# Layer-0 further rounds gathered into one pass at the last body, on the PE and DVE streams

A Trainium2 kernel in raw Bass, reviewed for correctness before it was run.

## The reference

~~~python
import numpy as np
import jax
import jax.numpy as jnp
def _softmax(x, axis=-1):
    return jax.nn.softmax(x, axis=axis)
def _gelu(x):
    return jax.nn.gelu(x, approximate=True)
def _silu(x):
    return jax.nn.silu(x)
def _sigmoid(x):
    return jax.nn.sigmoid(x)
def _layernorm(x, axis=-1, eps=1e-05):
    m = jnp.mean(x, axis=axis, keepdims=True)
    v = jnp.var(x, axis=axis, keepdims=True)
    return (x - m) / jnp.sqrt(v + eps)
def _scatter_add(tgt, idx, src, axis=0):
    return tgt.at[idx].add(src)
def _segment_sum(src, seg, n):
    return jax.ops.segment_sum(src, seg, n)
kernel_name = 'mk_gnn_preln_d2_gnn_r8_0fe3b5'
def setup_inputs(seed: int=0):
    np.random.seed(seed)
    _w = jnp.asarray
    def _rec_inputs():
        import jax
        import jax.numpy as jnp
        _gk = jax.random.key(seed)
        x = -0.0005121 + 1.001 * jax.random.normal(jax.random.fold_in(_gk, 1), (6250, 64), jnp.float32)
        src = jax.random.randint(jax.random.fold_in(_gk, 2), (200000,), 0, 6250, jnp.int32)
        dst = jnp.minimum((6250 * jax.random.uniform(jax.random.fold_in(_gk, 3), (200000,)) ** 2.0).astype(jnp.int32), 49999)
        _o = jnp.argsort(dst, stable=True)
        src = src[_o]
        dst = dst[_o]
        edge_attr_64 = -2.25437e-05 + 0.999858 * jax.random.normal(jax.random.fold_in(_gk, 12), (200000, 64), jnp.float32)
        edge_weight = jax.random.uniform(jax.random.fold_in(_gk, 13), (200000,), jnp.float32, 0.0, 1)
        return (x, src, dst, edge_attr_64, edge_weight)
    x, src, dst, edge_attr_64, edge_weight = _rec_inputs()
    def _L0_gnn_setup():
        import jax, jax.numpy as jnp
        import numpy as np
        N_NODES = 6250
        N_EDGES = 100000
        D_IN = 64
        D_OUT = 64
        key = jax.random.key(seed)
        k_x, k_src, k_dst, k_w, k_b = jax.random.split(key, 5)
        x = jax.random.normal(k_x, (N_NODES, D_IN), dtype=jnp.float32)
        edge_src = jax.random.randint(k_src, (N_EDGES,), 0, N_NODES, dtype=jnp.int64)
        edge_dst = jax.random.randint(k_dst, (N_EDGES,), 0, N_NODES, dtype=jnp.int64)
        edge_w = jnp.ones((N_EDGES,), dtype=jnp.float32)
        W = jax.random.normal(k_w, (D_IN, D_OUT), dtype=jnp.float32) * (1.0 / np.sqrt(D_IN))
        b = jax.random.normal(k_b, (D_OUT,), dtype=jnp.float32) * 0.01
        return {'x': x, 'edge_src': edge_src, 'edge_dst': edge_dst, 'edge_w': edge_w, 'W': W, 'b': b}
    _L0_gnn_all = _L0_gnn_setup()
    _L0_gnn_in = {k: v for k, v in _L0_gnn_all.items() if k in ('W', 'b')}
    del _L0_gnn_all
    def _L1_gnn_setup():
        import jax, jax.numpy as jnp
        import numpy as np
        N_NODES = 12500
        N_EDGES = 125000
        D_NODE = 64
        D_EDGE = 64
        key = jax.random.key(seed)
        ks = jax.random.split(key, 8)
        node_features = jax.random.normal(ks[0], (N_NODES, D_NODE), dtype=jnp.float32)
        edge_features = jax.random.normal(ks[1], (N_EDGES, D_EDGE), dtype=jnp.float32)
        src = jax.random.randint(ks[2], (N_EDGES,), 0, N_NODES)
        tgt = jax.random.randint(ks[3], (N_EDGES,), 0, N_NODES)
        fan_msg = D_NODE + D_EDGE
        W_msg = jax.random.uniform(ks[4], (fan_msg, D_NODE), dtype=jnp.float32, minval=-1.0 / np.sqrt(fan_msg), maxval=1.0 / np.sqrt(fan_msg))
        b_msg = jnp.zeros((D_NODE,), dtype=jnp.float32)
        W_upd = jax.random.uniform(ks[5], (D_NODE, D_NODE), dtype=jnp.float32, minval=-1.0 / np.sqrt(D_NODE), maxval=1.0 / np.sqrt(D_NODE))
        b_upd = jnp.zeros((D_NODE,), dtype=jnp.float32)
        eps = jnp.zeros((1,), dtype=jnp.float32)
        return {'node_features': node_features, 'edge_features': edge_features, 'W_msg': W_msg, 'b_msg': b_msg, 'W_upd': W_upd, 'b_upd': b_upd, 'eps': eps, 'src': src, 'tgt': tgt}
    _L1_gnn_all = _L1_gnn_setup()
    _L1_gnn_in = {k: v for k, v in _L1_gnn_all.items() if k in ('W_msg', 'b_msg', 'W_upd', 'b_upd', 'eps')}
    del _L1_gnn_all
    return {'x': x, 'src': src, 'dst': dst, 'edge_attr_64': edge_attr_64, 'edge_weight': edge_weight, 'L0_gnn_W': _L0_gnn_in['W'], 'L0_gnn_b': _L0_gnn_in['b'], 'L1_gnn_W_msg': _L1_gnn_in['W_msg'], 'L1_gnn_b_msg': _L1_gnn_in['b_msg'], 'L1_gnn_W_upd': _L1_gnn_in['W_upd'], 'L1_gnn_b_upd': _L1_gnn_in['b_upd'], 'L1_gnn_eps': _L1_gnn_in['eps']}
def reference(x, src, dst, edge_attr_64, edge_weight, L0_gnn_W, L0_gnn_b, L1_gnn_W_msg, L1_gnn_b_msg, L1_gnn_W_upd, L1_gnn_b_upd, L1_gnn_eps):
    import jax
    import jax.numpy as jnp
    def _L0_gnn_ref(x, edge_src, edge_dst, edge_w, W, b):
        import jax, jax.numpy as jnp
        import numpy as np
        N_NODES = 6250
        N_EDGES = 100000
        D_IN = 64
        D_OUT = 64
        h = x @ W + b
        msgs = edge_w[:, None] * h[edge_src]
        agg = jax.ops.segment_sum(msgs, edge_dst, num_segments=N_NODES)
        deg = jax.ops.segment_sum(edge_w, edge_dst, num_segments=N_NODES)
        agg = agg / (deg[:, None] + 1e-06)
        return jax.nn.relu(agg)
    def _L1_gnn_ref(node_features, edge_features, W_msg, b_msg, W_upd, b_upd, eps, src, tgt):
        import jax, jax.numpy as jnp
        import numpy as np
        N_NODES = 12500
        N_EDGES = 125000
        D_NODE = 64
        D_EDGE = 64
        src_feats = node_features[src]
        msg_in = jnp.concatenate([src_feats, edge_features], axis=-1)
        messages = jax.nn.gelu(msg_in @ W_msg + b_msg)
        agg = jax.ops.segment_sum(messages, tgt, num_segments=node_features.shape[0])
        h = (1.0 + eps) * node_features + agg
        out = jax.nn.gelu(h @ W_upd + b_upd)
        return out
    h = jnp.maximum(_layernorm(x, axis=-1), 0.0)
    x = x + _L0_gnn_ref(h, src, dst, edge_weight, L0_gnn_W, L0_gnn_b)
    h = jnp.maximum(_layernorm(x, axis=-1), 0.0)
    x = x + _L1_gnn_ref(h, edge_attr_64, L1_gnn_W_msg, L1_gnn_b_msg, L1_gnn_W_upd, L1_gnn_b_upd, L1_gnn_eps, src, dst)
    return x
_drawn_inputs = setup_inputs
def setup_inputs(seed=0):
    import zlib
    import numpy as np
    out = dict(_drawn_inputs(seed))
    spreads = {'L1_gnn_b_msg': (0.0, 0.1), 'L1_gnn_b_upd': (0.0, 0.382)}
    factors = {'edge_weight': 3.58, 'L0_gnn_b': 8.0}
    for name, (base, spread) in spreads.items():
        noise = np.random.default_rng([zlib.crc32(name.encode()), seed]).standard_normal(out[name].shape)
        drawn = base * np.exp(spread * noise) if base else spread * noise
        out[name] = jnp.asarray(drawn.astype(out[name].dtype))
    for name, factor in factors.items():
        out[name] = (out[name] * factor).astype(out[name].dtype)
    return out
~~~

## The kernel before

This version passed the check below.

Parts that the change does not touch are left out, as marked.

~~~python
import concourse.bass as bass
from concourse import mybir
from contextlib import ExitStack
from dataclasses import dataclass
@dataclass(frozen=True)
class Zone:
    index: int
    first: int
    end: int
    JA: int
    WT: int
    WP: int
    tiles_before: int
    gathers_before: int
    slots: int
    J: int
    @property
    def JH(self):
        return self.J - self.JA
    @property
    def tiles(self):
        return self.slots * self.JA
# ... lines 23 to 53 left out
):
# ... lines 55 to 61 left out
    ALU = mybir.AluOpType
    ACT = mybir.ActivationFunctionType
    AX = mybir.AxisListType
    N, D = x.shape
    E = src.shape[0]
    P = 128
    NB = -(-N // P)
    FULL = N // P
    TAIL = N - FULL * P
    KB = 7
    UNITS = NB // KB
    assert UNITS * KB == NB and FULL == NB - 1 and TAIL > 0
    KD = KB * D
    J = 8
    G = P * J
    SLOTS = 4
    NG = -(-E // G)
    NG = -(-NG // SLOTS) * SLOTS
    BODIES = NG // SLOTS
    LAST = NG - 1
    assert (NG - 1) * G < E <= NG * G
    TWICE = NG * G - E
    assert TWICE % J == 0
    WIN = 72
    MAXW = -(-N // WIN)
    DA = D + 1
    HALF = (P, NG - P)
    ROWS2 = (HALF[1] - 1) // 16 * 16
    LN_EPS = 1e-5
    DEG_EPS = 1e-6
    KH = 2
    KW = -(-NB // KH)
    BANKS1 = 4
    ZONES, STRETCHES = [], []
    for bodies, ja, wt, wp in ((16, 5, 5, 1), (BODIES - 16, 4, 10, 2)):
        before = ZONES[-1] if ZONES else None
        ZONES.append(Zone(len(ZONES), before.end if before else 0, (before.end if before else 0) + bodies, ja, wt, wp,
                          before.tile(before.end) if before else 0, before.gathered(before.end) if before else 0,
                          SLOTS, J))
    assert ZONES[-1].end == BODIES
    JA = max(z.JA for z in ZONES)
    JH = max(z.JH for z in ZONES)
    RING = max(z.ring for z in ZONES)
    TILES = max(z.tiles for z in ZONES)
    COLS = max(z.cols for z in ZONES)
    GCOLS = max(z.group_cols for z in ZONES)
    RCOLS = max(z.ring * KW * z.WT for z in ZONES)
    HCOLS = max(z.ring * (KH * P + KW * z.WT) for z in ZONES)
    SCOLS = max(KH * P + z.WP * KW * z.WT for z in ZONES)
    assert all(KH * KW * z.WT <= 512 and z.tiles % BANKS1 == 0 and z.cols <= 512 and z.group_cols <= P
               and z.first * SLOTS % 32 == 0 for z in ZONES) and KH * P <= 256 and JA * P <= TWICE
    def zone_of(b):
        return next((z for z in ZONES if z.first <= b < z.end), None)
    for b in range(BODIES):
        zones = tuple(zone_of(b + i) for i in range(3))
        if STRETCHES and STRETCHES[-1][2] == zones:
# ... lines 118 to 120 left out
    KA = KB
    NA = UNITS
    SPAN = KA * P
    PICKS = 2
    J0 = J - PICKS
    GATHERED = ZONES[-1].gathered(BODIES)
    BANKS = (3, 5)
    BANKS = (3, 5)
    SPLIT = 2
    ROUND_STEPS = 10 + TILES
    h0_table = nc.dram_tensor("h0_table", (N, D), fp32, kind="Internal").ap()
    p1_table = nc.dram_tensor("p1_table", (N, D), fp32, kind="Internal").ap()
    keys = nc.dram_tensor("keys", (KB, NG, PICKS * P), i16, kind="Internal").ap()
    least = nc.dram_tensor("least", (JA, NG), fp32, kind="Internal").ap()
    QB = (KB + 1) // 2
    BANK = 512
    assert QB * P == BANK and KB * DA <= BANK
    CONSTS = 7
    ctx = ExitStack()
    with ctx:
        def sb(name, shape, dt=fp32):
            return ctx.enter_context(nc.sbuf_tensor(name, shape, dt))
        def sem(name):
            return ctx.enter_context(nc.semaphore(name))
# ... lines 145 to 157 left out
        with nc.sbuf_tensor("adj", [P, KH * KW, COLS], fp32) as adj:
            for z in ZONES:
                kind = fp32 if z.WP == 1 else f32r
                with nc.sbuf_tensor(f"hot_p{z.index}", [P, z.ring, KH * P], kind) as hot_p[z.index], \
                        nc.sbuf_tensor(f"hot_c{z.index}", [P, z.ring, KW * z.WT], kind) as hot_hi[z.index]:
# ... lines 163 to 173 left out
        early = adj[:, :, :].rearrange("p k c -> p (k c)")
        iota_i = early[:, 0:KH * P].bitcast(i32)
        key = early[:, KH * P:KH * P + 2 * PICKS * P].rearrange("p (i t e) -> p i t e", i=2, t=PICKS)
        calc = early[:, KH * P + 2 * PICKS * P:KH * P + 3 * PICKS * P].bitcast(i32).rearrange(
            "p (t e) -> p t e", t=PICKS)
        lo_rows = early[:, KH * P + 3 * PICKS * P:KH * P + 3 * PICKS * P + NG]
        iota_p = sb("iota_p", [P, KH * P])
        iota_c = sb("iota_c", [P, KH * P])
        eye2 = sb("eye2", [P, D])
        ones_col = sb("ones_col", [P, 1])
        place_i = sb("place_i", [P, len(ZONES)], i32)
        place = sb("place", [P, len(ZONES)])
        tile_lo = sb("tile_lo", [P, 2, JA])
        tile_hi = sb("tile_hi", [P, 2, JA])
        tile_i = sb("tile_i", [P, 2, 1], i32)
        rel_tab = sb("rel_tab", [P, JA, NG], i16)
        a_tab = sb("a_tab", [P, JA, NG], i16)
        adj_tab = sb("adj_tab", [P, NG, 4, JA])
        row_r = sb("row_r", [1, 3, BODIES])
        row_g = sb("row_g", [1, NG])
        row_b = sb("row_b", [1, BODIES, 2], i32)
        slow_at = sb("slow_at", [1, SLOTS, JA], i32)
        node_i = sb("node_i", [P, 1], i32)
        with nc.sbuf_tensor("src_raw", [P, 2, G], i32) as src_raw, nc.sbuf_tensor("dst_raw", [P, 2, G], i32) as dst_raw:
            pass
        for z in ZONES:
            if z.WP == 2:
                with nc.sbuf_tensor(f"hot_lo{z.index}", [P, z.ring, KW * z.WT], f32r) as hot_lo[z.index]:
                    pass
        hot_rest = sb("hot_rest", [P, RCOLS])
        for z in ZONES:
            kind = fp32 if z.WP == 1 else f32r
            with nc.sbuf_tensor(f"slow_p{z.index}", [P, KH * P], kind) as slow_p[z.index], \
                    nc.sbuf_tensor(f"slow_hi{z.index}", [P, KW * z.WT], kind) as slow_hi[z.index]:
                if z.WP == 2:
                    with nc.sbuf_tensor(f"slow_lo{z.index}", [P, KW * z.WT], kind) as slow_lo[z.index]:
                        pass
        slow_rest = sb("slow_rest", [P, SCOLS])
        scal = sb("scal", [P, SLOTS, 4, JA])
        wd_all = sb("wd", [P, 2, COLS])
# ... lines 214 to 234 left out
        stat = sb("stat", [P, 2, 5])
        stat_i = sb("stat_i", [P, 2, 1], i32)
        row_f = sb("row_f", [1, 3, NG])
        minus_row = sb("minus_row", [1, NG])
        base_bc = sb("base_bc", [P, NG])
        row_i = sb("row_i", [1, NG, 4], i32)
        x_sb = sb("x_sb", [P, NB, D])
        h_sb = sb("h_sb", [P, NB, D])
# ... lines 243 to 248 left out
        sums_sb = sb("sums_sb", [P, N + WIN])
        idx = sb("idx", [P, SLOTS, J], i32)
        rows = sb("rows", [P, SLOTS, J, DA])
        ea = sb("ea", [P, SLOTS, J * D])
# ... lines 253 to 270 left out
        ps = ctx.enter_context(nc.psum_tensor("ps", [P, 8, 512], fp32))
# ... lines 272 to 362 left out
        s_done = sem("group1_summed")
        s_passed = sem("waits_passed")
        s_et = sem("edge_attr_transposed")
        s_etc = sem("edge_attr_T_copied")
# ... lines 367 to 382 left out
        def _(sp):
# ... lines 384 to 434 left out
            for z in ZONES:
                for j in range(z.JA):
                    sp.dma_start(lo_rows[j * z.WT:(j + 1) * z.WT, z.groups],
                                 least[j:j + 1, z.groups].to_broadcast(
                                     [z.WT, (z.end - z.first) * SLOTS])).then_inc(s_leastr, 16)
            for half in range(2):
                r = HALF[half]
# ... lines 442 to 477 left out
            for s in range(SLOTS):
                sp.wait_ge(s_et, (BODIES - 2) * SLOTS + s + 1)
                load_ea((BODIES - 1) * SLOTS + s, s)
                next_bc(BODIES - 2, s + 3)
# ... lines 482 to 529 left out
        def _(act):
# ... lines 531 to 553 left out
            def high(u):
                nc.scalar.copy(parts[:, 0, :, u, :], unit(h_sb, u)).then_inc(s_hi, 1)
            def take(first, to, done):
                for half in range(2):
                    r = HALF[half]
                    act.wait_ge(s_tr, first + half + 1)
                    for m in range(2):
                        last = nc.scalar.copy(
# ... lines 562 to 590 left out
            def copy_block(z, b, t):
                act.wait_ge(s_block, z.tile(b) + (t + 1 + RING))
                nc.scalar.copy(adj[:, :, t * z.WT:(t + 1) * z.WT], psA[t % BANKS1][:, 0:KH * KW * z.WT].rearrange(
                    "p (k w) -> p k w", w=z.WT)).then_inc(s_adj, 1)
            def copy_blocks(z, b, s, more):
                for j in range(z.JA):
                    copy_block(z, b, s * z.JA + j)
                if more:
                    act.wait_ge(s_tile, z.tile(b) + s * z.JA)
                    copy_scal(b * SLOTS + (s + 3), (s + 3) % SLOTS)
            def copy_sums(z, b):
                act.wait_ge(s_sumT, b + 1)
                nc.scalar.copy(xs[:, 0:z.cols], psX[:, 0:z.cols]).then_inc(s_sumTc, 1)
            def hot(layer, b, s):
                act.wait_ge(s_dw[layer], b * SLOTS + (s + 1))
# ... lines 606 to 624 left out
            def next_dw(z, b, s):
                act.wait_ge(s_done, b * SLOTS + (s + 1))
                copy_dw(0, b * SLOTS + s, s % SLOTS, z)
            def first(b, here, ahead, further):
                for s in range(2):
                    weigh(here, b, s, (b + 1) * SLOTS + s if ahead else s)
# ... lines 631 to 690 left out
            def message(b, s):
                act.wait_ge(s_et, b * SLOTS + (s + 1))
                nc.scalar.copy(eT[:, :], psT[:, :]).then_inc(s_etc, 1)
                hot(1, b, s)
                act.wait_ge(s_used[s], b + (1 + BODIES + 1))
                nc.scalar.activation(msgs[s], pre[:, s % 2, :], ACT.Gelu_apprx_tanh).then_inc(s_msg, 1)
            act.wait_ge(s_tabw[1], (UNITS + 1) * 16)
            act.wait_ge(s_parts, UNITS)
            with act.Fori(0, BODIES - 1) as b:
                for s in range(SLOTS):
                    message(b, s)
# ... lines 702 to 704 left out
            for s in range(SLOTS):
                message(BODIES - 1, s)
                if s < 2:
                    act.wait_ge(s_done, 2 * NG - SLOTS + s + 3)
# ... lines 709 to 713 left out
        def _(pe):
# ... lines 715 to 767 left out
            def blocks_of(z, b, s):
                for j in range(z.JA):
                    t = s * z.JA + j
                    pe.wait_ge(s_tile, z.tile(b) + (t + 1))
                    pe.wait_ge(s_adj, z.tile(b) + (t + 1))
                    block_product(z, psA[t % BANKS1], hot_p[z.index][:, t % z.ring, :], hot_c(z, t % z.ring)).then_inc(
                        s_block, 1)
            def adjacency_sums(z, b):
                pe.wait_ge(s_adj, z.tile(b) + (z.tiles + BANKS1))
                pe.wait_ge(s_sumTc, b + 1)
                for n in range(NB):
                    h = n % 2 * D
                    last = nc.tensor.matmul(psX[h:h + D, 0:z.cols], h_sb[:, n, :], adj[:, n, 0:z.cols],
                                            start=(n < 2), stop=(n >= NB - 2))
                last.then_inc(s_sumT, 1)
            def sums_back(z, b):
                pe.wait_ge(s_sumTc, b + 2)
                pe.wait_ge(s_wd, b + 1)
                pe.wait_ge(s_sumc, b + 1)
                n = z.group_cols
                for s in range(SLOTS):
                    nc.tensor.matmul(psY[0:n, s, 0:D], xs[:, s * n:(s + 1) * n], eye2[:, :], start=True, stop=True)
                    last = nc.tensor.matmul(psY[0:n, s, D:DA], wd[z.index][:, 1, s, :, :].rearrange("p j w -> p (j w)"),
                                            ones_col[:, :], start=True, stop=True)
                last.then_inc(s_sum, 1)
            def further_rounds(z, b, more):
                with pe.If((more & (1 << SLOTS)) > 0):
                    count = pe.value_load(row_b[0:1, bass.ds(b, 1), 0], min_val=1, max_val=N)
                    before = pe.value_load(row_b[0:1, bass.ds(b, 1), 1], min_val=0, max_val=N * BODIES)
                    pe.wait_ge(s_sumTc, b + 2)
                    pe.sem_inc(s_passed, 1)
                    with pe.Fori(0, count) as i:
                        k = (before + i) * (TILES + 1)
                        for t in range(z.tiles):
                            pe.wait_ge(s_st, k + (t + 1))
                            block_product(z, psX, slow_p[z.index][:, :], slow_c(z)).then_inc(s_sp, 1)
                        pe.wait_ge(s_st, k + (TILES + 1))
                        nc.tensor.matmul(psX[D:DA, 0:z.cols], ones_col[:, :],
                                         slow_wd[z.index][:, 1, :, :, :].rearrange("p s j w -> p (s j w)"),
                                         start=True, stop=True)
                        for n in range(NB):
                            last = nc.tensor.matmul(psX[0:D, 0:z.cols], h_sb[:, n, :], adj[:, n, 0:z.cols],
                                                    start=(n == 0), stop=(n == NB - 1))
                        last.then_inc(s_sp, 1 + TILES - z.tiles)
            def product(layer, s, lhs, width, sets, done, z=None):
                n = J if layer else z.JH + 1
                hot = hots[s] if layer else hots1[s]
                for j in range(n):
                    at = j % sets * width
# ... lines 817 to 819 left out
            def window(layer, b, s, lhs, width, sets, z=None):
                pe.wait_ge(s_oh[layer], b * SLOTS + (s + 1))
                pe.wait_ge(s_acc[layer], b * SLOTS + (s + 1))
                product(layer, s, lhs, width, sets, s_win, z)
            def more_flags(b):
                return pe.value_load(row_i[0:1, bass.ds(b * SLOTS, 1), 3], min_val=0, max_val=2 ** (SLOTS + 1) - 1)
            def more_windows(layer, b, s, lhs, width, sets, more, z=None):
                g = b * SLOTS + s
                with pe.If((more & (1 << s)) > 0):
                    count = pe.value_load(row_i[0:1, bass.ds(g, 1), 1], min_val=1, max_val=MAXW)
                    before = pe.value_load(row_i[0:1, bass.ds(g, 1), 2], min_val=0, max_val=MAXW * NG)
                    with pe.Fori(0, count - 1) as i:
                        pe.wait_ge(s_more_oh[layer], before + i + 1)
                        product(layer, s, lhs, width, sets, s_more_win, z)
            idle = ident[:, :].bitcast(bf16)
            IDLE = 192
            def busy(n):
                for _ in range(n):
                    nc.tensor.matmul(psG, idle[:, 0:P], idle[:, 0:IDLE], start=True, stop=True)
            pe.wait_ge(s_dwt, 4)
            for s in range(SLOTS):
                blocks_of(ZONES[0], 0, s)
            adjacency_sums(ZONES[0], 0)
            def first(b, here, ahead, further):
                more = more_flags(b)
                further_rounds(here, b, more)
                if ahead:
                    blocks_of(ahead, b + 1, 0)
                sums_back(here, b)
                for s in range(1, SLOTS, 2):
                    if s > 1 and ahead:
                        blocks_of(ahead, b + 1, s - 1)
                    if ahead:
                        blocks_of(ahead, b + 1, s)
                    if s == 1:
                        pe.wait_ge(s_sumc, b + 2)
                    for r in (s - 1, s):
                        if not ahead and r == SLOTS - 1:
                            busy(28)
                        pe.wait_ge(s_used[r], b + 2)
                        window(0, b, r, lambda j, r=r: wrows[r][:, j, :], DA, 1, here)
                    for r in (s - 1, s):
                        more_windows(0, b, r, lambda j, r=r: wrows[r][:, j, :], DA, 1, more, here)
                if ahead:
                    adjacency_sums(ahead, b + 1)
            for start, end, zones in STRETCHES:
                if end - start > 1:
                    with nc.Fori(start, end, engines=(mybir.EngineType.PE,), hint_back_edge=True) as b:
                        first(b, *zones)
                else:
                    first(start, *zones)
            pe.wait_ge(s_done, NG + SLOTS)
            pe.wait_ge(s_acc[0], NG + 2)
# ... lines 873 to 915 left out
            def edge_product(b, s, shift):
                g = b * SLOTS + (s + shift)
                pe.wait_ge(s_etc, g + 1)
                if shift:
                    pe.wait_ge(s_used[s], b + (1 + BODIES + 1))
                for q in range(J // 2):
                    last = nc.tensor.matmul(psM[:, q * P:(q + 1) * P], eT[:, q * P:(q + 1) * P],
# ... lines 923 to 928 left out
            def second(b, last_body):
                for s in range(SLOTS):
                    if not (last_body and s == SLOTS - 1):
                        edge_transpose(b, s, 1)
                        picks(b, s + 1)
# ... lines 934 to 937 left out
                    if s % 2:
                        pe.wait_ge(s_msg, b * SLOTS + (s + 1 + 2))
                        for r in (s - 1, s):
                            window(1, b, r, lambda j, r=r: msgs[r][:, j * D:(j + 1) * D], D, 2)
                    if not last_group:
                        edge_product(b, s, 1)
                    if s == 0:
                        more = more_flags(b)
                    if s % 2:
                        for r in (s - 1, s):
                            more_windows(1, b, r, lambda j, r=r: msgs[r][:, j * D:(j + 1) * D], D, 2, more)
            with pe.Fori(0, BODIES - 1) as b:
                second(b, False)
            second(BODIES - 1, True)
            pe.wait_ge(s_done, 2 * NG + SLOTS)
            pe.wait_ge(s_acc[1], NG + 2)
# ... lines 954 to 959 left out
        def _(dve):
# ... lines 961 to 985 left out
            def variance(layer, u):
                dve.wait_ge(s_sq[layer], u + 1)
                nc.vector.tensor_reduce(m(1, u), sq[:, u % 2, :, :], AX.X, ALU.add).then_inc(s_var[layer], 1)
            def normed(layer, u):
                dve.wait_ge(s_std[layer], u + 1)
                step(nc.vector.reciprocal(m(3, u), m(2, u)))
                nc.vector.scalar_tensor_tensor(out=unit(h_sb, u), in0=unit(h_sb, u), scalar=0.0,
                                               in1=mb(3, u), op0=ALU.max, op1=ALU.mult).then_inc(s_h[layer], 1)
            def low(u):
                dve.wait_ge(s_hi, u + 1)
# ... lines 996 to 1034 left out
            for half in range(2):
                r = HALF[half]
                nc.vector.tensor_reduce(stat[0:r, half, 0:1], dst_f[0:r, half, :], AX.X, ALU.min)
                meta(nc.vector.tensor_reduce(stat[0:r, half, 1:2], dst_f[0:r, half, :], AX.X, ALU.max))
                meta(nc.vector.tensor_tensor(stat[0:r, half, 2:3], stat[0:r, half, 1:2], stat[0:r, half, 0:1],
                                             ALU.subtract))
# ... lines 1041 to 1047 left out
                v = dst_f[0:r, half, 0:JA * P].rearrange("r (j p) -> r j p", j=JA)
                nc.vector.tensor_reduce(tile_lo[0:r, half, :], v, AX.X, ALU.min).then_inc(s_least, 1)
                meta(nc.vector.tensor_reduce(tile_hi[0:r, half, :], v, AX.X, ALU.max))
                dve.wait_ge(s_least, half + 1)
                meta(nc.vector.tensor_tensor(tile_hi[0:r, half, :], tile_hi[0:r, half, :], tile_lo[0:r, half, :],
                                             ALU.subtract))
                for z in ZONES:
                    own = slice(max(z.first * SLOTS - half * P, 0), min(z.end * SLOTS - half * P, r))
                    if own.start >= own.stop:
                        continue
                    meta(nc.vector.tensor_reduce(tile_i[own, half, :], tile_hi[own, half, 0:z.JA], AX.X, ALU.max))
                    share = -(-8192 // z.WT)
                    assert all(0 <= (n * share >> 13) - n // z.WT <= (n > 1000) for n in range(N))
# ... lines 1061 to 1073 left out
            meta(nc.vector.tensor_copy(row_i[:, :, 0:3].rearrange("a g q -> a q g"), row_f[:, :, :]))
            meta(nc.vector.tensor_scalar(row_f[:, 2, :], row_f[:, 1, :], 1.0, None, ALU.is_gt))
            bits = row_f[:, 2, :].rearrange("a (b s) -> a b s", s=SLOTS)
            for s in reversed(range(SLOTS - 1)):
                meta(nc.vector.scalar_tensor_tensor(out=bits[:, :, s], in0=bits[:, :, s + 1], scalar=2.0,
                                                    in1=bits[:, :, s], op0=ALU.mult, op1=ALU.add))
            meta(nc.vector.tensor_copy(row_g[:, :], psC[:, 0:NG]))
            meta(nc.vector.tensor_reduce(row_r[:, 0, :], row_g[:, :].rearrange("a (b s) -> a b s", s=SLOTS),
                                         AX.X, ALU.max))
            meta(nc.vector.tensor_tensor_scan(row_r[:, 1, :], row_r[:, 0, :], minus_row[:, 0:BODIES], 0.0,
                                              ALU.add, ALU.add))
            meta(nc.vector.tensor_scalar_add(row_r[:, 0, :], row_r[:, 0, :], -1.0))
            meta(nc.vector.tensor_tensor(row_r[:, 1, :], row_r[:, 1, :], row_r[:, 0, :], ALU.subtract))
            meta(nc.vector.tensor_copy(row_b[:, :, :].rearrange("a b q -> a q b"), row_r[:, 0:2, :]))
            meta(nc.vector.tensor_scalar(row_r[:, 2, :], row_r[:, 0, :], 0.0, None, ALU.is_gt))
            meta(nc.vector.scalar_tensor_tensor(out=bits[:, :, 0], in0=row_r[:, 2, :], scalar=float(2 ** SLOTS),
                                                in1=bits[:, :, 0], op0=ALU.mult, op1=ALU.add))
            meta(nc.vector.tensor_copy(row_i[:, :, 3], row_f[:, 2, :]))
            dve.wait_ge(s_base_ps, 1)
            meta(nc.vector.tensor_copy(base_bc[:, :], psS[:, 0:NG]))
            dve.wait_ge(s_dwt, 2)
            dve.wait_ge(s_leastr, 16 * (1 + sum(z.JA for z in ZONES)))
            meta(nc.vector.tensor_tensor(rel_tab[:, :, :], dst_tab[:, 0:JA, :], lo_bc[:, :, :], ALU.subtract))
            meta(nc.vector.tensor_copy(lo_row[:, :, :], lo_bc[0:1, :, :]))
            meta(nc.vector.memset(rel_tab[:, :, LAST:NG], -20000))
            meta(nc.vector.tensor_tensor(dst_tab[:, 0:J, :], dst_tab[:, 0:J, :],
                                         base_bc[:, :].unsqueeze(1).to_broadcast([P, J, NG]), ALU.subtract))
            meta(nc.vector.memset(dst_tab[:, 0:TWICE // P, LAST:NG], -20000))
            meta(nc.vector.memset(dst_tab[0:TWICE % P, TWICE // P:TWICE // P + 1, LAST:NG], -20000))
            meta(nc.vector.memset(dst_tab[:, J, :], -20000))
            for z in ZONES:
                n = z.group_cols
                meta(nc.vector.scalar_tensor_tensor(out=dst_tab[0:n, J, z.groups], in0=lo_rows[0:n, z.groups],
                                                    scalar=place[0:n, z.index:z.index + 1],
                                                    in1=base_bc[0:n, z.groups], op0=ALU.add, op1=ALU.subtract))
            meta(nc.vector.tensor_copy(high_i[:, :, :], src_tab[:, 0:JA, :]))
            meta(nc.vector.tensor_scalar(high_i[:, :, :], high_i[:, :, :], 7, None, ALU.logical_shift_right))
# ... lines 1111 to 1151 left out
            def build(z, b, s):
                dve.wait_ge(s_scal, b * SLOTS + (s + 1))
                for j in range(z.JA):
                    t = s * z.JA + j
                    if not (isinstance(b, int) and b == z.first):
                        dve.wait_ge(s_block, z.tile(b) + (t + 1 + RING - z.ring))
# ... lines 1158 to 1187 left out
            def picked_rows(b, q):
                g = b * SLOTS + q
                bank = BANKS[q % 2]
                dve.wait_ge(s_picked, g + 1)
                dve.wait_ge(s_used[q % SLOTS], b + (BODIES + q // SLOTS + 1))
                dve.wait_ge(s_prow, g + 1)
                of = mask[:, bass.ds(g, 1), :, :].rearrange("p g t a -> p (g t) a")
# ... lines 1195 to 1198 left out
                nc.vector.tensor_reduce(rows[:, q % SLOTS, J0:J, 0:D],
                                        sel[:, :, :, :].rearrange("p t a d -> p t d a"),
                                        AX.X, ALU.add).then_inc(s_prow, 1)
            def more_flags(b):
                return dve.value_load(row_i[0:1, bass.ds(b * SLOTS, 1), 3], min_val=0, max_val=2 ** (SLOTS + 1) - 1)
            def base_of(b, s):
                return dve.value_load(row_i[0:1, bass.ds(b * SLOTS + s, 1), 0], min_val=0, max_val=N - 1)
            def sums(layer, b, s, width, base, more, z=None):
                g = b * SLOTS + s
                par = s % 2
# ... lines 1209 to 1211 left out
                nc.vector.tensor_tensor(to, to, psW[par][0:width, :], ALU.add).then_inc(s_acc[layer], 1)
                with dve.If((more & (1 << s)) > 0):
                    count = dve.value_load(row_i[0:1, bass.ds(g, 1), 1], min_val=1, max_val=MAXW)
                    before = dve.value_load(row_i[0:1, bass.ds(g, 1), 2], min_val=0, max_val=MAXW * NG)
                    dve.wait_ge(s_acc[layer], b * SLOTS + (s + 3))
                    dve.sem_inc(s_passed, 1)
                    with dve.Fori(0, count - 1) as i:
                        k = before + i + 1
                        n = J if layer else z.JH + 1
                        nc.vector.tensor_scalar_add(dw[:, s, 0, 0:n], dw[:, s, 0, 0:n],
                                                    -float(WIN)).then_inc(s_more_dw[layer], 1)
                        dve.wait_ge(s_more_dw[layer], k)
                        onehots(layer, s, s_more_oh[layer], z)
                        dve.wait_ge(s_more_win[layer], k)
                        at_node = nc.s_assert_within(base + i * WIN + WIN, 0, N - 1, skip_runtime_bounds_check_because=(
                            "a group has just enough windows to reach its greatest target, which is below N"))
                        to = sums_sb[0:width, bass.ds(at_node, WIN)]
                        nc.vector.tensor_tensor(to, to, psW[par][0:width, :], ALU.add).then_inc(s_more_acc[layer], 1)
                        dve.wait_ge(s_more_acc[layer], k)
                nc.vector.memset(tick[:, s:s + 1], 0.0).then_inc(s_done, 1)
            def further_rounds(z, b, more):
                with dve.If((more & (1 << SLOTS)) > 0):
                    count = dve.value_load(row_b[0:1, bass.ds(b, 1), 0], min_val=1, max_val=N)
                    before = dve.value_load(row_b[0:1, bass.ds(b, 1), 1], min_val=0, max_val=N * BODIES)
                    with dve.Fori(0, count) as i:
                        done = before + i
                        base, steps = done * ROUND_STEPS, [0]
                        def one(ins, n=1):
                            steps[0] += n
                            ins.then_inc(s_sv, n)
                            dve.wait_ge(s_sv, base + steps[0])
                            dve.sem_inc(s_passed, 1)
                        at = slice(0, z.JA)
                        rel = of_body(z, rel_tab, b)
                        lo = lo_row[:, at, bass.ds(b * SLOTS, SLOTS)].rearrange("p j s -> p s j")
                        one(nc.vector.tensor_scalar_add(rel, rel, -float(z.WT)))
                        one(nc.vector.tensor_tensor(slow[:, 0, :, at], of_body(z, a_tab, b), rel, ALU.add))
                        one(nc.vector.tensor_scalar(slow[:, 1, :, at], rel, z.WT - 0.5, None, ALU.is_lt))
                        one(nc.vector.scalar_tensor_tensor(out=slow[:, 2, :, at], in0=rel, scalar=-0.5,
                                                           in1=slow[:, 1, :, at], op0=ALU.is_gt, op1=ALU.mult))
# ... lines 1252 to 1256 left out
                        dve.wait_ge(s_sv, base + steps[0])
                        dve.sem_inc(s_passed, 1)
                        one(nc.vector.tensor_scalar(lo, lo, float(z.WT), float(N - 1), ALU.add, ALU.min))
                        one(nc.vector.tensor_copy(slow_at[:, :, at], lo))
# ... lines 1261 to 1268 left out
                        dve.wait_ge(s_sp, (done + 1) * (TILES + 1))
                        dve.sem_inc(s_passed, 1)
                        for t in range(z.tiles):
                            s, j = t // z.JA, t % z.JA
                            to = dve.value_load(slow_at[0:1, s, j:j + 1], min_val=0, max_val=N - 1)
                            to = sums_sb[0:DA, bass.ds(to, z.WT)]
                            one(nc.vector.tensor_tensor(to, to, psX[0:DA, t * z.WT:(t + 1) * z.WT], ALU.add),
# ... lines 1276 to 1279 left out
            dve.wait_ge(s_srct, 2)
            keep = high_i[:, 0:PICKS, :]
            meta(nc.vector.tensor_copy(keep, src_tab[:, J0:J, :]))
            highest(keep, keep)
            meta(nc.vector.tensor_copy(high_f[:, 0:PICKS, :], keep))
            nc.vector.tensor_tensor(mask[:, :, :, :].rearrange("p g t a -> p t g a"),
                                    high_f[:, 0:PICKS, :].unsqueeze(3).to_broadcast([P, PICKS, NG, NA]),
                                    iota[:, 0:NA].unsqueeze(1).unsqueeze(1).to_broadcast([P, PICKS, NG, NA]),
                                    ALU.is_equal).then_inc(s_mask, 1)
            dve.wait_ge(s_zero, 1)
            dve.wait_ge(s_mask, 1)
            tile_weights(ZONES[0], 0)
            for s in range(2, SLOTS):
                build(zone_of(0), 0, s)
            for s in range(2):
                build(zone_of(1), 1, s)
            def first(b, here, ahead, further):
                more = more_flags(b)
                further_rounds(here, b, more)
                for s in range(SLOTS):
                    dve.wait_ge(s_dw[0], b * SLOTS + (s + 1))
                    onehots(0, s, s_oh[0], here)
                    if s < 2 and ahead:
                        build(ahead, b + 1, s + 2)
                    if s >= 2 and further:
                        build(further, b + 2, s - 2)
                    if s >= 2 and not ahead:
                        dve.wait_ge(s_sumT, BODIES)
                        make_pick(0, s - 2)
                    if s == 0:
                        rows_of_sums(here, b)
                        if ahead:
                            tile_weights(ahead, b + 1)
                    if s % 2 == 0:
                        base0 = base_of(b, s)
                    else:
                        base1 = base_of(b, s)
                        sums(0, b, s - 1, DA, base0, more, here)
                        sums(0, b, s, DA, base1, more, here)
            for start, end, zones in STRETCHES:
                if end - start > 1:
                    with dve.Fori(start, end) as b:
                        first(b, *zones)
                else:
                    first(start, *zones)
            def residual(u):
                dve.wait_ge(s_agg, u + 1)
# ... lines 1327 to 1331 left out
                nc.vector.scalar_tensor_tensor(out=unit(x_sb, u), in0=unit(h_sb, u), scalar=0.0, in1=unit(x_sb, u),
                                               op0=ALU.max, op1=ALU.add).then_inc(s_x1, 1)
                dve.wait_ge(s_x1, u + 1)
            def table_rows(u):
# ... lines 1336 to 1370 left out
            def second(b, last_body):
                for s in range(SLOTS):
                    if not last_body or s < 2:
                        next_pick(b, s + 2)
                    if s == 0:
                        more = more_flags(b)
                    if s % 2 == 0:
                        even = base_of(b, s)
                    else:
                        odd = base_of(b, s)
                    if not (last_body and s == SLOTS - 1):
                        picked_rows(b, s + 1)
                        message_sum(b, s, 1)
                    if s % 2:
                        sums(1, b, s - 1, P, even, more)
                        sums(1, b, s, P, odd, more)
            with dve.Fori(0, BODIES - 1) as b:
                second(b, False)
            second(BODIES - 1, True)
            for u in range(UNITS + 1):
                if u < UNITS:
# ... lines 1392 to 1399 left out
_INS = ["x", "src", "dst", "edge_attr_64", "edge_weight", "L0_gnn_W", "L0_gnn_b", "L1_gnn_W_msg",
        "L1_gnn_b_msg", "L1_gnn_W_upd", "L1_gnn_b_upd", "L1_gnn_eps"]
_OUTS = [((6250, 64), "float32")]
def kernel(**inputs):
    import numpy as _np
    import concourse.bacc as _bacc
    from concourse import mybir as _mybir
    from concourse.bass_utils import run_bass_kernel_spmd as _run
    nc = _bacc.Bacc("TRN2", target_bir_lowering=False, num_devices=1)
    arrays, args = {}, []
    for name in _INS:
        a = _np.ascontiguousarray(inputs[name])
        arrays[f"in_{name}_dram"] = a
        args.append(nc.dram_tensor(f"in_{name}_dram", a.shape, _mybir.dt.from_np(a.dtype), kind="ExternalInput").ap())
    for i, (shape, dtype) in enumerate(_OUTS):
        dt = _mybir.dt.from_np(_np.dtype(dtype))
        args.append(nc.dram_tensor(f"out_{i}_dram", shape, dt, kind="ExternalOutput").ap())
# ... lines 1417 to 1421 left out
~~~

## The change

Bodies whose tiles span more nodes than the zone's window need further adjacency rounds, and each body of the first layer used to test for them on both PE and DVE. The change takes that test out of the per-body path. A new flag, `row_any`, holds whether any body needs a round. When it is set, the last body walks all bodies of both zones once and runs their rounds in the same order and with the same semaphore numbering as before.

~~~diff
--- before.py
+++ after.py
@@ -191,8 +191,9 @@
         adj_tab = sb("adj_tab", [P, NG, 4, JA])
         row_r = sb("row_r", [1, 3, BODIES])
         row_g = sb("row_g", [1, NG])
         row_b = sb("row_b", [1, BODIES, 2], i32)
+        row_any = sb("row_any", [1, 1], i32)
         slow_at = sb("slow_at", [1, SLOTS, JA], i32)
         node_i = sb("node_i", [P, 1], i32)
         with nc.sbuf_tensor("src_raw", [P, 2, G], i32) as src_raw, nc.sbuf_tensor("dst_raw", [P, 2, G], i32) as dst_raw:
             pass
@@ -789,14 +790,12 @@
                     nc.tensor.matmul(psY[0:n, s, 0:D], xs[:, s * n:(s + 1) * n], eye2[:, :], start=True, stop=True)
                     last = nc.tensor.matmul(psY[0:n, s, D:DA], wd[z.index][:, 1, s, :, :].rearrange("p j w -> p (j w)"),
                                             ones_col[:, :], start=True, stop=True)
                 last.then_inc(s_sum, 1)
-            def further_rounds(z, b, more):
-                with pe.If((more & (1 << SLOTS)) > 0):
+            def further_rounds(z, b):
+                with pe.If((more_flags(b) & (1 << SLOTS)) > 0):
                     count = pe.value_load(row_b[0:1, bass.ds(b, 1), 0], min_val=1, max_val=N)
                     before = pe.value_load(row_b[0:1, bass.ds(b, 1), 1], min_val=0, max_val=N * BODIES)
-                    pe.wait_ge(s_sumTc, b + 2)
-                    pe.sem_inc(s_passed, 1)
                     with pe.Fori(0, count) as i:
                         k = (before + i) * (TILES + 1)
                         for t in range(z.tiles):
                             pe.wait_ge(s_st, k + (t + 1))
@@ -839,11 +838,18 @@
             pe.wait_ge(s_dwt, 4)
             for s in range(SLOTS):
                 blocks_of(ZONES[0], 0, s)
             adjacency_sums(ZONES[0], 0)
+            def all_rounds():
+                with pe.If(pe.value_load(row_any[0:1, 0:1], min_val=0, max_val=1) > 0):
+                    pe.wait_ge(s_sumTc, BODIES + 1)
+                    for z in ZONES:
+                        with pe.Fori(z.first, z.end) as b:
+                            further_rounds(z, b)
             def first(b, here, ahead, further):
                 more = more_flags(b)
-                further_rounds(here, b, more)
+                if not ahead:
+                    all_rounds()
                 if ahead:
                     blocks_of(ahead, b + 1, 0)
                 sums_back(here, b)
                 for s in range(1, SLOTS, 2):
@@ -1088,8 +1094,9 @@
             meta(nc.vector.tensor_scalar(row_r[:, 2, :], row_r[:, 0, :], 0.0, None, ALU.is_gt))
             meta(nc.vector.scalar_tensor_tensor(out=bits[:, :, 0], in0=row_r[:, 2, :], scalar=float(2 ** SLOTS),
                                                 in1=bits[:, :, 0], op0=ALU.mult, op1=ALU.add))
             meta(nc.vector.tensor_copy(row_i[:, :, 3], row_f[:, 2, :]))
+            meta(nc.vector.tensor_reduce(row_any[:, :], row_r[:, 2, :], AX.X, ALU.max))
             dve.wait_ge(s_base_ps, 1)
             meta(nc.vector.tensor_copy(base_bc[:, :], psS[:, 0:NG]))
             dve.wait_ge(s_dwt, 2)
             dve.wait_ge(s_leastr, 16 * (1 + sum(z.JA for z in ZONES)))
@@ -1228,10 +1235,15 @@
                         to = sums_sb[0:width, bass.ds(at_node, WIN)]
                         nc.vector.tensor_tensor(to, to, psW[par][0:width, :], ALU.add).then_inc(s_more_acc[layer], 1)
                         dve.wait_ge(s_more_acc[layer], k)
                 nc.vector.memset(tick[:, s:s + 1], 0.0).then_inc(s_done, 1)
-            def further_rounds(z, b, more):
-                with dve.If((more & (1 << SLOTS)) > 0):
+            def all_rounds():
+                with dve.If(dve.value_load(row_any[0:1, 0:1], min_val=0, max_val=1) > 0):
+                    for z in ZONES:
+                        with dve.Fori(z.first, z.end) as b:
+                            further_rounds(z, b)
+            def further_rounds(z, b):
+                with dve.If((more_flags(b) & (1 << SLOTS)) > 0):
                     count = dve.value_load(row_b[0:1, bass.ds(b, 1), 0], min_val=1, max_val=N)
                     before = dve.value_load(row_b[0:1, bass.ds(b, 1), 1], min_val=0, max_val=N * BODIES)
                     with dve.Fori(0, count) as i:
                         done = before + i
@@ -1294,9 +1306,10 @@
             for s in range(2):
                 build(zone_of(1), 1, s)
             def first(b, here, ahead, further):
                 more = more_flags(b)
-                further_rounds(here, b, more)
+                if not ahead:
+                    all_rounds()
                 for s in range(SLOTS):
                     dve.wait_ge(s_dw[0], b * SLOTS + (s + 1))
                     onehots(0, s, s_oh[0], here)
                     if s < 2 and ahead:
~~~

## The check

The check is the build for the chip, then a run in the instruction-level simulator with its race detector on. The run must end, and the outputs must be finite and agree with the reference within bounds. The ways it can end:

A. it passes
B. a data race: two accesses to the same memory (SBUF, PSUM or DRAM) that nothing orders, a PSUM bank conflict among them
C. a semaphore race: a wait that different increments can meet, or an increment or clear that is not ordered with a wait and can change what the wait sees
D. deadlock or hang: instructions wait on each other for ever, whether the build finds the cycle, the simulator stops, or the run times out
E. NaN or inf turns up in an output or on the way
F. wrong values: finite, but they differ from the reference by more than the check allows
G. a read of memory that was never written or still holds another tile's data, or an access out of bounds
H. the build refuses the kernel: no space, an operand or instruction that the hardware rules do not allow, or a check of the builder such as low-precision accumulation
I. the chip stops the program with an error

## The review, before the run

Sizes: NG = 196, SLOTS = 4, BODIES = 49, two zones (bodies 0–15 and 16–48). The last stretch is the single body 48 with `ahead` None. `if not ahead: all_rounds()` is therefore emitted once per engine, with b a Python integer there.

**Round numbering.** `before` comes from `row_b[..., 1]`, a running count over bodies. `for z in ZONES` with `Fori(z.first, z.end)` visits bodies in ascending order on both engines, so `(before + i) * (TILES + 1)` and `done * ROUND_STEPS` still advance without gaps. Per round, PE adds z.tiles plus `1 + TILES - z.tiles` to `s_sp`, which is TILES + 1 in either zone. This matches DVE's `(done + 1) * (TILES + 1)`.

**psX and adj against ACT.** The old guard was `s_sumTc >= b + 2`; at b = 48 that is 50. The new one is `pe.wait_ge(s_sumTc, BODIES + 1)`, also 50. It stands before the first block product, so ACT has copied the last sums out of psX and PE has finished reading adj. No `blocks_of` or `adjacency_sums` follows in layer 0. DVE's use of psX comes after `s_sp`, hence after that wait.

**Progress.** `adjacency_sums` for body 48 is issued at the end of PE body 47. DVE builds that body's tiles in bodies 46 and 47. Reaching 50 therefore needs nothing from DVE body 48. PE and DVE read the same flags, so they enter the same rounds.

**State that must survive until body 48.** `rel_tab` and `a_tab` are full per-group tables with their own allocations, `lo_row` is indexed by group, and `row_b` is per body. A round changes only its own body's slices, and earlier builds of that body are complete. h_sb is still the layer-0 table, since `adjacency_sums` has just used it.

**Two zones in one pass.** `slow_p` and `slow_hi` of the zones appear to share the bytes reserved by `slow_rest`. DVE waits for the whole round on `s_sp` before it can start the next, so zone 1 cannot overwrite operands PE still reads. For the sums, zone 0 uses 100 columns of psX and adj, zone 1 uses 160; both fit.

**sums_sb on DVE.** Body 47's last sums and the first round may touch the same nodes on one engine. The Trainium skill's VectorE page says program order alone does not make this safe. The first `one(...)` increments `s_sv` and waits on it. The queue is in order, so that also covers the earlier sums; the existing `stat` reductions rely on the same rule. A hidden wait indexed by the old b would be weaker now, but this wait and `s_sp` already cover it.

**row_any.** It is a max over `row_r[:, 2, :]`, which holds 0.0 or 1.0, written as int32. The `tile_i` reduction already uses this form. It is issued through `meta`, so DVE's later load is ordered. PE reaches it after many `s_tile` waits on later DVE work. The range 0 to 1 in `value_load` is right.

**Removed `sem_inc(s_passed)` on PE.** No visible code waits on `s_passed`, and its count depends on data. A wait directly before a loop already occurs on ACT (`s_parts`, then `act.Fori`).

**Names and registers.** `more_flags` is defined before either `all_rounds` is called. Body 48 is not itself in a loop, so the new b takes the place of the old loop variable.

**Is the path live?** Near node 6250 there are about 16 edges per node, so a 128-edge tile crosses ten nodes about 2–3 % of the time. A few late bodies may take rounds.

**Numerics.** Only the order of fp32 additions changes.

**Least trust.** The extra `meta(...)` comes in the middle of the setup chain. If another engine waited on a fixed count of that semaphore, its wait would pass one step early. The visible cross-engine points use their own semaphores (`s_least`, `s_base_ps`, `s_dwt`). The other small doubt is four more bytes per partition in a tightly overlaid SBUF.

Chances: A 0.86, B 0.04, C 0.01, D 0.02, E 0.005, F 0.02, G 0.01, H 0.03, I 0.005

Forecast: A

## The result

The version passed the check. It also gave the right result on a Trainium2 chip.

## Why

As far as the printed lines show, the move is safe because every round now runs at a point where the ordinary path is no longer using psX and adj, and the waits say so.

**Once per engine.** `first(b, here, ahead, further)` emits the rounds under `if not ahead`. Only body 48 has no body ahead. Its `zones` tuple differs from body 47's, so it is a stretch of one and goes through `first(start, *zones)` outside any loop. PE and DVE therefore each emit `all_rounds()` once, and both read the same flags.

**psX.** PE writes it in `adjacency_sums`, ACT reads it in `copy_sums`, and a round overwrites it. The sums of body b wait for `s_sumTc` at b + 1, and `sums_back` waits for b + 2, so the copy for body 48 brings it to 50. `pe.wait_ge(s_sumTc, BODIES + 1)` is that 50. Leaving the old `b + 2` inside the new loop would have been the small slip. For body 0 it asks for 2, met long before, so a block product could have written psX while ACT still read body 48's sums.

**adj.** The same wait implies `s_sumT` for body 48, so PE has finished reading adj before the first block product. In the lines shown, DVE touches psX only after `s_sp`, which PE increments after that wait. No `blocks_of` follows in layer 0 to refill adj.

**After the rounds.** In the last body the wait shown directly in front of `make_pick` is the one for `s_sumT` at BODIES, and that does not count rounds. `all_rounds()` stands before it on DVE, and each round makes DVE wait for `(done + 1) * (TILES + 1)` on `s_sp`. If picks share adj's bytes, which the left-out lines would show, calling the rounds after `make_pick` would have been wrong.

**Counts.** `before` is a running total over bodies. Both engines walk zones and bodies upward, so `k` and `done` advance without gaps. PE adds z.tiles plus `1 + TILES - z.tiles` per round, which is TILES + 1 in either zone. Walking the zones in another order on both engines would have put the waits out of step with the totals.

**State.** `rel_tab`, `a_tab` and `lo_row` are indexed by group and `row_b` by body, so delaying a body's rounds loses nothing that these hold. A buffer holding only the current body's values would have broken here.

**The flag.** `row_any` is the maximum of `row_r[:, 2, :]`, which `ALU.is_gt` made 0 or 1. Reducing `row_r[:, 0, :]` instead would have exceeded the `max_val=1` given to `value_load` wherever a body needs more than one further round.

**What is not settled.** Nothing shown says whether any round ran. The node density gives about 16 edges per node at the end, so a 128-edge tile there spans ten nodes only in a few per cent of cases. Zone 0 has about 49 edges per node even at its last body, so a 128-edge tile covers about three nodes of a five-node window. Zone 1 has sixteen tiles a body and the rate falls quickly toward earlier bodies, so a round in one of the last bodies is by this estimate about as likely as none at all. Rounds in both zones in one pass are very unlikely with this data, so the shared bytes of `slow_p` across zones rest on reading alone (not run, as far as is shown). The result is consistent with correct rounds but would also follow if `row_any` were 0.

## On a chip

Here the chip run also gave the right result, but how many inputs were drawn is not shown, and a branch on `row_any` or on a body's flag is tried on a chip only if the data takes it. Timing also matters: the Trainium skill's VectorE page reports stale reads between consecutive operations of one engine without a semaphore, so the `s_sv` waits in the rounds should not be dropped on silicon. That rests on the skill page and the code; which branches ran rests on nothing shown.

## The review in hindsight

The forecast of A was right. The deciding step was the psX guard: "The old guard was `s_sumTc >= b + 2`; at b = 48 that is 50. The new one is `pe.wait_ge(s_sumTc, BODIES + 1)`, also 50." Together with the note that no `blocks_of` or `adjacency_sums` follows, this closed the main risk of moving the rounds.

Two gaps are real, though they did not change the letter. The review did not look at `make_pick` in the last body, whose wait on `s_sumT` does not count rounds; if picks share adj's bytes, its place after `all_rounds()` is what keeps it safe. It also said "A few late bodies may take rounds" without drawing the consequence that the zone-0 rounds, and so the change of zone inside one pass, would almost surely go untested. The place named as least trusted, the extra `meta(...)`, caused no failure in the check.

## What to carry to other kernels

When guarded work moves out of a loop to a later point, recompute each of its waits for the new point: a wait indexed by the old loop variable may already be met and no longer guard anything. List the buffers the moved work shares with its new neighbours, those that come after it included, and find the wait that covers each. Check that its state is kept per trip and that its running counts are visited in the same order on every engine. A pass says little about a data-dependent branch unless the data is known to take it.
